# A change to a kernel

A Trainium2 kernel in raw Bass. Each change is traced through the code before it is run; then its result is given, and at the end why.

## The inputs

The reference program's inputs, by name, type and shape:

~~~text
x: float32 [6250, 256]
src: int32 [100000]
dst: int32 [100000]
edge_type_16: int32 [100000]
edge_weight: float32 [100000]
edge_weight1: float32 [100000, 1]
L0_gnn_weight: float32 [256, 256]
L0_gnn_bias: float32 [256]
L1_gnn_weight: float32 [16, 256, 256]
L1_gnn_gate_weight: float32 [16, 256, 1]
L2_gnn_W: float32 [256, 256]
L2_gnn_att: float32 [1, 4, 128]
L2_gnn_b: float32 [256]
L3_gnn_W: float32 [256, 8, 32]
L3_gnn_att_src: float32 [8, 32]
L3_gnn_att_dst: float32 [8, 32]
L3_gnn_bias: float32 [256]
~~~

## The kernel

This version passes the check below. Parts that the changes do not touch are left out, as marked.

~~~python
from contextlib import ExitStack, contextmanager
import concourse.bass as bass
from concourse import mybir
F32 = mybir.dt.float32
I32 = mybir.dt.int32
BF16 = mybir.dt.bfloat16
ALU = mybir.AluOpType
ACT = mybir.ActivationFunctionType
AX = mybir.AxisListType
RMAX = bass.bass_isa.ReduceOp.max
P = 128
N, E, F, R = 6250, 100000, 256, 16
NT = (N + P - 1) // P
NP = NT * P
LAST = N - (NT - 1) * P
# ... lines 16 to 18 left out
NSR = SC * P
# ... lines 20 to 23 left out
H = 8
C = F // H
W = F + 2 * H
# ... lines 27 to 29 left out
class Chain:
    def __init__(self, eng, sem, n=0):
        self.eng, self.sem, self.n = eng, sem, n
    def __call__(self, ins):
        self.n = self.n + 1
        ins.then_inc(self.sem, 1)
        self.eng.wait_ge(self.sem, self.n)
@contextmanager
def semaphores(nc, prefix):
    held = []
    def sem(name):
        held.append(nc.alloc_semaphore(name=prefix + name))
        return held[-1]
    yield sem
    nc.clear_and_free_semaphores(held)
    nc.all_engine_barrier()
def freed(eng, sem, value):
    if not isinstance(value, int) or value > 0:
        eng.wait_ge(sem, value)
# ... lines 49 to 63 left out
    _, values = nc.values_load_multi_w_load_instructions(
        t["tile_row"][0:1, span(b * G, G)], engines=(eng.engine,), min_val=0, max_val=NT - 1,
        skip_runtime_bounds_check_because="a step's tile counts at most NT - 1 tile ends")
# ... lines 67 to 74 left out
def flat(ap):
    return ap.rearrange("a b -> (a b)")
def prepare(nc, t, ins):
    ctx = ExitStack()
    with ctx:
        def sb(name, shape, dt=F32):
            return ctx.enter_context(nc.sbuf_tensor("prep_" + name, shape, dt))
        sem = ctx.enter_context(semaphores(nc, "prep_"))
# ... lines 83 to 98 left out
        here, before = sb("here", [P, NSR]), sb("before", [P, NSR])
# ... lines 100 to 102 left out
        ps = [ctx.enter_context(nc.psum_tensor(f"prep_ps{i}", [P, 1024], F32)) for i in range(2)]
# ... lines 104 to 111 left out
        with nc.Block() as block:
# ... lines 113 to 168 left out
            def _(pool):
# ... lines 170 to 184 left out
                nc.gpsimd.affine_select(out=t["ident"][:, :], in_=t["ident"][:, :], compare_op=ALU.not_equal, fill=1.0,
                                        base=0, pattern=[[-1, P]], channel_multiplier=1).then_inc(s["consts"], 1)
                nc.gpsimd.affine_select(out=t["earlier"][:, :], in_=t["ones"][:, :], compare_op=ALU.is_gt, fill=0.0,
                                        base=0, pattern=[[-1, P]], channel_multiplier=1).then_inc(s["consts"], 1)
                v = t["valid"][:, (NT - 1) * H:NT * H]
                nc.gpsimd.affine_select(out=v, in_=v, compare_op=ALU.is_ge, fill=-BIG,
                                        base=LAST - 1, pattern=[[0, H]], channel_multiplier=-1).then_inc(s["consts"], 1)
# ... lines 192 to 199 left out
            def _(dve):
# ... lines 201 to 237 left out
                for k in range(FIELDS):
                    dve.wait_ge(s["turned"], k + 1)
                    v = t["edges"][:, :, k]
                    nc.vector.tensor_copy(v[:, 0:512], ps[k % 2][:, 0:512]).then_inc(s["taken"], 1)
                    nc.vector.tensor_copy(v[:, 512:NSR], ps[k % 2][:, 512:NSR]).then_inc(s["taken"], 1)
            @block.tensor
            def _(pe):
                pe.wait_ge(s["ready_t"], 1)
                nb = NB // BP
                nc.tensor.matmul(pc[:, 0:NT - 1], t["ones"][0:nb, :], count[0:nb, :], start=True, stop=True).then_inc(s["counted"], 1)
                pe.wait_ge(s["steps_ready"], 1)
                nc.tensor.transpose(pc[0:SC, 256:256 + P], tile_of[:, :], t["ident"][:, :]).then_inc(s["tile_t"], 1)
                pe.wait_ge(s["split_min"], 2)
                pe.wait_ge(s["tile_c"], 1)
                for k in range(2):
                    freed(pe, s["split_t"], k)
                    nc.tensor.transpose(pc[0:SC, 384:384 + P], split[:, k, :], t["ident"][:, :]).then_inc(s["split_p"], 1)
                pe.wait_ge(s["ready_t"], 2)
                for k in range(FIELDS):
                    if k >= 2:
                        pe.wait_ge(s["taken"], 2 * (k - 1))
                    for c in range(SC):
                        last = nc.tensor.transpose(ps[k % 2][:, c * P:(c + 1) * P], rows[k][:, c, :], t["ident"][:, :])
# ... lines 261 to 267 stand in the diff
        def sb(n, shape, dt=F32):
            return ctx.enter_context(nc.sbuf_tensor(name + n, shape, dt))
# ... lines 270 to 276 stand in the diff
            w = sb("w", [P, 2, F])
        stats = sb("stats", [P, NT, 6])
        mean, diff, var, std = (sb(n, [P, NT]) for n in ("mean", "diff", "var", "std"))
        rstd, shift = sb("rstd", [P, NT]), sb("shift", [P, NT])
        eps = sb("eps", [P, 1])
        h = sb("h", [P, 2, F])
        hT = sb("hT", [P, 2, 2, P])
        pT = [ctx.enter_context(nc.psum_tensor(name + f"pT{i}", [P, 512], F32)) for i in range(2)]
        if layer == 1:
            gate_w, gate, msg = sb("gate_w", [P, 2, R]), sb("gate", [P, 2, R]), sb("msg", [P, 2, R, F])
            pm = [ctx.enter_context(nc.psum_tensor(name + f"pm{i}", [P, 512], F32)) for i in range(4)]
            pg = [ctx.enter_context(nc.psum_tensor(name + f"pg{i}", [P, 512], F32)) for i in range(2)]
        else:
            pm = [ctx.enter_context(nc.psum_tensor(name + f"pm{i}", [P, 512], F32)) for i in range(2)]
# ... lines 291 to 297 stand in the diff
        weights_in, eps_set, chain, stat_done = sem("weights_in"), sem("eps_set"), sem("chain"), sem("stat_done")
        var_ready, std_ready, scale_ready = sem("var_ready"), sem("std_ready"), sem("scale_ready")
        normed, turned, copied, prod, taken, written = (both(n) for n in ("normed", "turned", "copied", "prod", "taken", "written"))
# ... lines 301 to 307 stand in the diff
                second(it, 0)
                first(it + 1, 0)
                second(it, 1)
            first(0, 0)
            pair(0)
            with eng.Fori(1, NT // 2) as it:
                pair(it)
            second(NT // 2, 0)
        def pipeline_two(eng, first, between, second):
            def pair(it, last=False):
# ... lines 318 to 320 left out
                if not last:
# ... lines 322 to 330 left out
            pair(NT // 2 - 1, last=True)
            second(NT // 2, 0)
        with nc.Block() as block:
            @block.sync
            def _(sp):
                if layer == 1:
                    for c in range(2):
                        sp.dma_start(w[:, c, :].rearrange("p (r o) -> p r o", r=R),
                                     ins[weight][:, c * P:(c + 1) * P, :].rearrange("r p o -> p r o")).then_inc(weights_in, 16)
                    with nc.allow_non_contiguous_dma(reason="small gate weights"):
# ... lines 341 to 356 stand in the diff
                        for slot in range(4):
                            sp.wait_ge(emptied[slot], it * 4 + (2 * par + 2))
                        sp.dma_start(t["msg_table"].rearrange("(r t p) f -> t p r f", r=R, p=P)[at(i)].rearrange("a p r f -> (a p) r f"),
                                     msg[:, par, :, :]).then_inc(written[par], 16)
                    if attention:
                        sp.wait_ge(scored[par], it + 1)
                        sp.dma_start(t["head_table"].rearrange("(t p) f -> t p f", p=P)[at(i)].rearrange("a p f -> (a p) f"),
                                     row[:, par, 0:F + H]).then_inc(written[par], 16)
                if layer == 0:
                    sp.wait_ge(zero_set, 1)
                    for a in t["sums"]:
                        sp.dma_start(a.rearrange("(t p) f -> p t f", p=P), zero[:, :].unsqueeze(1).to_broadcast([P, NT + 1, F])).then_inc(written[0], 16)
                    sp.wait_ge(written[0], 16 * K0)
                if layer:
                    store(0, 0)
                    store(0, 1)
                    with sp.Fori(1, NT // 2) as it:
                        store(it, 0)
                        store(it, 1)
# ... lines 376 to 381 stand in the diff
                act.wait_ge(var_ready, 1)
                nc.scalar.activation(std[:, :], var[:, :], ACT.Sqrt, bias=eps[:, 0:1]).then_inc(std_ready, 1)
                act.wait_ge(scale_ready, 1)
                def norm(it, par):
                    i = it * 2 + par
                    freed(act, turned[par], it)
                    nc.scalar.activation(h[:, par, :], t["x"][:, at(i), :].rearrange("p a f -> p (a f)"), ACT.Relu,
                                         bias=shift[:, at(i)], scale=rstd[:, at(i)]).then_inc(normed[par], 1)
                def copy(it, par):
                    freed(act, prod[par], it)
                    act.wait_ge(turned[par], it + 1)
                    nc.scalar.copy(hT[:, par, :, :].rearrange("p c n -> p (c n)"), pT[par][:, 0:F]).then_inc(copied[par], 1)
                def take(it, par):
                    i = it * 2 + par
                    if layer == 1:
                        act.wait_ge(gate_prod[par], it + 1)
                        freed(act, written[par], it * 16)
                        nc.scalar.activation(gate[:, par, :], pg[par][:, 0:R], ACT.Sigmoid).then_inc(taken[par], 1)
                        act.wait_ge(taken[par], it + 1)
                        for p in range(1, pairs, 2):
                            slot = p % 4
                            act.wait_ge(filled[slot], it * 4 + (2 * par + p // 4 + 1))
                            for r in range(2):
                                last = nc.scalar.activation(msg[:, par, 2 * p + r, :], pm[slot][:, r * F:(r + 1) * F], ACT.Copy,
                                                            scale=gate[:, par, 2 * p + r:2 * p + r + 1])
                            last.then_inc(emptied[slot], 1)
                        return
                    act.wait_ge(prod[par], it + 1)
# ... lines 410 to 417 left out
            def _(dve):
# ... lines 419 to 422 left out
                with dve.Fori(0, NT // 7) as c:
                    for k in range(7):
                        i = c * 7 + k
                        nc.vector.bn_stats(stats[:, at(i), :].rearrange("p a s -> p (a s)"),
                                           t["x"][:, at(i), :].rearrange("p a f -> p (a f)")).then_inc(stat_done, 1)
                dve.wait_ge(stat_done, NT)
                link(nc.vector.tensor_tensor(mean[:, :], stats[:, :, 1], stats[:, :, 4], ALU.add))
                link(nc.vector.tensor_tensor(diff[:, :], stats[:, :, 1], stats[:, :, 4], ALU.subtract))
                link(nc.vector.tensor_tensor(var[:, :], stats[:, :, 2], stats[:, :, 5], ALU.add))
                link(nc.vector.tensor_tensor(diff[:, :], diff[:, :], diff[:, :], ALU.mult))
                link(nc.vector.tensor_scalar_mul(diff[:, :], diff[:, :], 0.25))
                nc.vector.scalar_tensor_tensor(var[:, :], var[:, :], 1.0 / F, diff[:, :], ALU.mult, ALU.add).then_inc(var_ready, 1)
                dve.wait_ge(std_ready, 1)
                link(nc.vector.reciprocal(rstd[:, :], std[:, :]))
                nc.vector.scalar_tensor_tensor(shift[:, :], mean[:, :], -0.5, rstd[:, :], ALU.mult, ALU.mult).then_inc(scale_ready, 1)
                dve.wait_ge(weights_in, 16 * (4 if layer == 1 else n_weights))
                def copy(it, par):
                    if layer == 1:
                        freed(dve, filled[3], it * 4 + (2 * par - 2))
                    else:
                        freed(dve, prod[par], it)
                    dve.wait_ge(turned[par], it + 1)
                    nc.vector.tensor_copy(hT[:, par, :, :].rearrange("p c n -> p (c n)"), pT[par][:, 0:F]).then_inc(copied[par], 1)
                def finish(it, par):
                    i = it * 2 + par
                    if layer == 1:
                        dve.wait_ge(taken[par], it + 1)
                        for p in range(0, pairs, 2):
                            slot = p % 4
                            dve.wait_ge(filled[slot], it * 4 + (2 * par + p // 4 + 1))
                            nc.vector.tensor_tensor(msg[:, par, 2 * p:2 * p + 2, :], pm[slot][:, :].rearrange("p (r f) -> p r f", r=2),
                                                    gate[:, par, 2 * p:2 * p + 2].unsqueeze(2).to_broadcast([P, 2, F]), ALU.mult).then_inc(emptied[slot], 1)
# ... lines 455 to 484 stand in the diff
                def turn(it, par):
                    pe.wait_ge(normed[par], it + 1)
                    freed(pe, copied[par], it)
                    for c in range(2):
                        last = nc.tensor.transpose(pT[par][:, c * P:(c + 1) * P], h[:, par, c * P:(c + 1) * P], t["ident"][:, :])
                    last.then_inc(turned[par], 1)
                def multiply(it, par):
                    pe.wait_ge(copied[par], it + 1)
                    if layer != 1:
                        freed(pe, taken[par], it)
                        for c in range(2):
                            last = nc.tensor.matmul(pm[par][:, 0:F], hT[:, par, c, :], w[:, c, :], start=c == 0, stop=c == 1)
                        last.then_inc(prod[par], 1)
                        return
                    freed(pe, taken[par], it)
                    for c in range(2):
                        last = nc.tensor.matmul(pg[par][:, 0:R], hT[:, par, c, :], gate_w[:, c, :], start=c == 0, stop=c == 1)
                    last.then_inc(gate_prod[par], 1)
                    for p in range(pairs):
                        slot = p % 4
                        freed(pe, emptied[slot], it * 4 + (2 * par + p // 4))
                        for c in range(2):
                            last = nc.tensor.matmul(pm[slot][:, :], hT[:, par, c, :], w[:, c, p * 2 * F:(p + 1) * 2 * F], start=c == 0, stop=c == 1)
                        last.then_inc(filled[slot], 1)
                pipeline(pe, turn, multiply)
def scatter_edges(nc, t, ins):
    name = "e0_"
    ctx = ExitStack()
    with ctx:
        def sb(n, shape, dt=F32):
            return ctx.enter_context(nc.sbuf_tensor(name + n, shape, dt))
        sem = ctx.enter_context(semaphores(nc, name))
        def both(n):
            return [sem(n + "0"), sem(n + "1")]
        srow = sb("srow", [P, 2, G, P])
        stage = sb("stage", [P, 2, G, FIELDS])
        S, M = sb("S", [P, 2, G, P]), sb("M", [P, 2, G, P])
        SM = sb("SM", [P, 2, G, P])
# ... lines 523 to 525 left out
        p_sm = [ctx.enter_context(nc.psum_tensor(name + f"psm{i}", [P, 4, P], F32)) for i in range(2)]
        p_sum = [ctx.enter_context(nc.psum_tensor(name + f"psum{i}", [P, 2, F], F32)) for i in range(4)]
        rows_in = both("rows_in")
        added = [sem(f"added{k}") for k in range(K0)]
        chain, pace, made, indexed = (sem(n) for n in ("chain", "pace", "made", "indexed"))
        sm_done, sm_copied, sum_done, sum_copied = (sem(n) for n in ("sm_done", "sm_copied", "sum_done", "sum_copied"))
        LINKS = 4
        with nc.Block() as block:
            @block.sync
            def _(sp):
                def load(it, u):
                    b = it * 2 + u
                    freed(sp, made, b - 1)
                    sp.dma_start(srow[:, u, :, :].rearrange("p g e -> p (g e)"),
                                 flat(t["src_step"][span(b * G, G), :]).partition_broadcast(P)).then_inc(rows_in[u], 16)
                batches(sp, load, 2)
            @block.vector
            def _(dve):
                def batch(it, u):
# ... lines 545 to 554 left out
                    for g in range(G):
                        last = nc.vector.scalar_tensor_tensor(unused[:, g, :], srow[:, u, g, :], stage[:, u, g, SRC:SRC + 1],
# ... lines 557 to 582 left out
                                                    t["agg"][:, bass.ds(tile[g], 1), 0:F].rearrange("p a f -> p (a f)"), start=True, stop=True)
# ... lines 584 to 615 left out
    TC = 7
    ctx = ExitStack()
    with ctx:
        part = ctx.enter_context(nc.sbuf_tensor("f0_part", [P, 2, K0, TC, F], F32))
        bias = ctx.enter_context(nc.sbuf_tensor("f0_bias", [P, F], F32))
        sem = ctx.enter_context(semaphores(nc, "f0_"))
        bias_in, parts_in, part_used, chain = sem("bias_in"), [sem("parts_in0"), sem("parts_in1")], sem("part_used"), sem("chain")
        with nc.Block() as block:
            @block.sync
            def _(sp):
                sp.dma_start(bias[:, :], ins["L0_gnn_bias"].partition_broadcast(P)).then_inc(bias_in, 16)
                for c in range(NT // TC):
                    freed(sp, part_used, c - 1)
                    for k in range(K0):
                        rows = t["sums"][k][c * TC * P:(c + 1) * TC * P, :]
                        sp.dma_start(part[:, c % 2, k, :, :], rows.rearrange("(t p) f -> p t f", p=P)).then_inc(parts_in[c % 2], 16)
            @block.vector
            def _(dve):
                link = Chain(dve, chain)
                dve.wait_ge(bias_in, 16)
                for c in range(NT // TC):
                    x, some = t["x"][:, c * TC:(c + 1) * TC, :], part[:, c % 2]
                    link(nc.vector.tensor_tensor(x, x, bias[:, :].unsqueeze(1).to_broadcast([P, TC, F]), ALU.add))
                    dve.wait_ge(parts_in[c % 2], (c // 2 + 1) * 16 * K0)
                    link(nc.vector.tensor_tensor(some[:, 0:2], some[:, 0:2], some[:, 2:4], ALU.add))
                    link(nc.vector.tensor_tensor(some[:, 0], some[:, 0], some[:, 1], ALU.add))
                    nc.vector.tensor_tensor(x, x, some[:, 0], ALU.add).then_inc(part_used, 1)
def relation_edges(nc, t, ins):
    name = "e1_"
    ctx = ExitStack()
    with ctx:
        def sb(n, shape, dt=F32):
            return ctx.enter_context(nc.sbuf_tensor(name + n, shape, dt))
        sem = ctx.enter_context(semaphores(nc, name))
        U = 4
        stage = sb("stage", [P, 2, G, FIELDS])
        S = sb("S", [P, 2, G, P])
        index = sb("index", [P, U, G], I32)
        rows = sb("rows", [P, U, G, F])
        p_sum = [ctx.enter_context(nc.psum_tensor(name + f"psum{i}", [P, 2, F], F32)) for i in range(4)]
# ... lines 656 to 660 left out
            def _(pool):
                def batch(it, u):
                    b = it * U + u
                    pool.wait_ge(indexed, b + 1)
                    freed(pool, sum_done, (b - (U - 1)) * 4)
                    pool.sem_inc(pace, 1)
                    for g in range(G):
                        nc.gpsimd.indirect_dma_start(rows[:, u, g, :], None, t["msg_table"][:, :],
                                                     bass.IndirectOffsetOnAxis(ap=index[:, u, g:g + 1], axis=0)).then_inc(gathered[u][g], 16)
                batches(pool, batch, U)
# ... lines 671 to 697 left out
                        row = t["agg"][:, bass.ds(tile[g], 1), 0:F].rearrange("p a f -> p (a f)")
# ... lines 699 to 712 left out
            def _(pe):
                def batch(it, u):
                    b = it * U + u
                    pe.wait_ge(made, b + 1)
                    for g in range(G):
                        if g % 2 == 0:
                            freed(pe, added, ((b - 1) * G + (g + 2)) * 2)
                        pe.wait_ge(gathered[u][g], it * 16 + 16)
                        last = nc.tensor.matmul(p_sum[g // 2][:, g % 2, :], S[:, u % 2, g, :], rows[:, u, g, :], start=True, stop=True)
                        if g % 2:
                            last.then_inc(sum_done, 1)
                batches(pe, batch, U)
def attention_edges(nc, t, ins, layer):
    name = f"a{layer}_"
    leaky = layer == 3
    ctx = ExitStack()
    with ctx:
        def sb(n, shape, dt=F32):
            return ctx.enter_context(nc.sbuf_tensor(name + n, shape, dt))
        def bank(n):
            return ctx.enter_context(nc.psum_tensor(name + n, [P, 512], F32))
        sem = ctx.enter_context(semaphores(nc, name))
        U = 4
        HG = H * G
        J = G + 1
        HJ = H * J
# ... lines 739 to 747 left out
        turned = sb("turned", [P, 2, H, J])
        up, top = sb("up", [HJ, P]), sb("top", [HJ, P])
# ... lines 750 to 757 left out
        scale = sb("scale", [P, H])
# ... lines 759 to 774 left out
        with nc.Block() as block:
            @block.sync
            def _(sp):
                def load(it, u):
                    b = it * U + u
                    freed(sp, s["scanned"], b - 1)
                    sp.dma_start(new_dst[:, u % 2, :], t["flag_rows"][span(b, 1)].rearrange("a h g e -> (a h g) e")).then_inc(new_in[u % 2], 16)
                    if leaky:
                        freed(sp, s["st_made"], b)
                        sp.dma_start(loc_row[:, :], flat(t["loc_step"][span(b * G, G), :]).partition_broadcast(P)).then_inc(loc_in, 16)
                batches(sp, load, U)
            @block.gpsimd
            def _(pool):
                nc.gpsimd.memset(rows[:, :, :, F:W], 0.0).then_inc(s["rows_set"], 1)
                pool.wait_ge(s["rows_set"], 1)
                def batch(it, u):
                    b = it * U + u
                    pool.wait_ge(s["indexed"], b + 1)
                    for g in range(G):
                        freed(pool, s["sum_done"], (b - U) * G + (g + 1))
                        pool.sem_inc(s["pace"], 1)
                        nc.gpsimd.indirect_dma_start(rows[:, u, g, 0:F + H], None, t["head_table"][:, :],
                                                     bass.IndirectOffsetOnAxis(ap=index[:, u, g:g + 1], axis=0)).then_inc(gathered[u], 16)
                batches(pool, batch, U)
# ... lines 799 to 922 left out
                        nc.vector.tensor_tensor(here, v, tops, ALU.subtract).then_inc(s["z_ready"], 1)
                        dve.wait_ge(s["raised"], b + 1)
                        nc.vector.tensor_tensor(z[0:1, 0, HG:], z[0:1, 0, HG:], top0, ALU.subtract).then_inc(s["z_ready"], 1)
# ... lines 926 to 943 left out
                    nc.vector.tensor_tensor(z[0:1, 0, HG:], z[0:1, 0, HG:], z[0:1, 1, HG:], ALU.min).then_inc(s["z_ready"], 1)
                    dve.wait_ge(s["z_ready"], b * 2 + 1)
                    nc.vector.tensor_tensor(z[:, 0, :], z[:, 0, :], z[:, 1, :], ALU.subtract).then_inc(s["z_ready"], 1)
# ... lines 947 to 962 left out
                        here = t["agg"][:, bass.ds(tile[g], 1), :].rearrange("p a f -> p (a f)")
# ... lines 964 to 970 left out
                            nc.vector.tensor_tensor(here[:, V], here[:, V], scale[:, :], ALU.mult).then_inc(s["old_scaled"], 1)
# ... lines 972 to 1030 left out
            def _(pe):
                def turn(it, u):
                    pe.wait_ge(s["packed"], it * U + u + 1)
                    pe.sem_inc(s["turn_pace"], 1)
                    nc.tensor.transpose(p_turn, turned[:, u % 2, :, :].rearrange("p h g -> p (h g)"), t["ident"][:, :]).then_inc(s["turned"], 1)
                def dst_scores(it, u, tile):
# ... lines 1037 to 1040 left out
                    for g in range(G):
                        last = nc.tensor.matmul(p_a[:, g * 3 * H:(g + 1) * 3 * H], ST[:, g * P:(g + 1) * P],
# ... lines 1043 to 1048 left out
                    nc.tensor.transpose(p_last, up[:, P - 1:P], t["ident"][0:HJ, 0:HJ])
                    nc.tensor.transpose(p_first, top[:, 0:1], t["ident"][0:HJ, 0:HJ]).then_inc(s["ends_turned"], 1)
# ... lines 1051 to 1054 left out
                    nc.tensor.transpose(p_carried[:, 0:1], flat1(join_up[:, u % 2, :, :]), t["ident"][0:1, 0:1])
                    nc.tensor.transpose(p_carried[:, 1:2], join_down[:, 1:HJ + 1], t["ident"][0:1, 0:1]).then_inc(s["carried_done"], 1)
# ... lines 1057 to 1060 left out
                    nc.tensor.transpose(p_top, top[:, :], t["ident"][0:HJ, 0:HJ]).then_inc(s["top_done"], 1)
# ... lines 1062 to 1075 left out
                def batch(it, u):
# ... lines 1077 to 1088 left out
                    if exists(b + 3):
                        turn(*ahead(it, u, 3))
                turn(0, 0)
                if leaky:
                    pe.wait_ge(s["split_off"], 5)
                for u in range(2):
                    turn_ends(0, u)
                    turn_joined(0, u)
                    if leaky:
                        dst_scores(0, u, tiles_of(nc, pe, t, u))
# ... lines 1099 to 1174 stand in the diff
    with ctx:
        bias = ctx.enter_context(nc.sbuf_tensor("f3_bias", [P, F], F32))
        inv = ctx.enter_context(nc.sbuf_tensor("f3_inv", [P, NT, H], F32))
        sem = ctx.enter_context(semaphores(nc, "f3_"))
        bias_in, chain, finished, stored = sem("bias_in"), sem("chain"), sem("finished"), sem("stored")
        with nc.Block() as block:
            @block.sync
            def _(sp):
                sp.dma_start(bias[:, :], ins["L3_gnn_bias"].partition_broadcast(P)).then_inc(bias_in, 16)
                for c in range(NT // TC):
                    sp.wait_ge(finished, c + 1)
                    full = min(TC, NT - 1 - c * TC)
                    rows = slice(c * TC * P, (c * TC + full) * P)
                    sp.dma_start(out[rows, :].rearrange("(t p) f -> p t f", p=P), t["x"][:, c * TC:c * TC + full, :]).then_inc(stored, 16)
                sp.dma_start(out[(NT - 1) * P:N, :], t["x"][0:LAST, NT - 1, :]).then_inc(stored, 16)
                sp.wait_ge(stored, 16 * (NT // TC + 1))
            @block.vector
            def _(dve):
                link = Chain(dve, chain)
                link(nc.vector.tensor_scalar_add(inv[:, :, :], t["agg"][:, :, F:F + H], 1e-16))
                link(nc.vector.reciprocal(inv[:, :, :], inv[:, :, :]))
                dve.wait_ge(bias_in, 16)
                for c in range(NT // TC):
                    some = slice(c * TC, (c + 1) * TC)
                    feats, x = t["agg"][:, some, 0:F], t["x"][:, some, :]
                    by_head = feats.rearrange("p t (h c) -> p t h c", h=H)
                    link(nc.vector.tensor_tensor(by_head, by_head, inv[:, some, :].unsqueeze(3).to_broadcast([P, TC, H, C]), ALU.mult))
                    link(nc.vector.tensor_tensor(feats, feats, bias[:, :].unsqueeze(1).to_broadcast([P, TC, F]), ALU.add))
                    nc.vector.scalar_tensor_tensor(x, feats, 0.0, x, ALU.max, ALU.add).then_inc(finished, 1)
def program(nc, ins, out):
    ctx = ExitStack()
    with ctx:
        def sb(name, shape, dt=F32):
            return ctx.enter_context(nc.sbuf_tensor(name, shape, dt))
        def dram(name, shape, dt=F32):
            return nc.dram_tensor(name, shape, dt, kind="Internal").ap()
        t = {
# ... lines 1212 to 1216 left out
            "ones": sb("ones", [P, P]), "ident": sb("ident", [P, P]), "earlier": sb("earlier", [P, P]),
# ... lines 1218 to 1226 left out
        t["agg"] = sb("agg", [P, NT, W])
        t["dst_score"], t["src_score"] = sb("dst_score", [P, NT, H]), sb("src_score", [P, NT, H])
        t["msg_table"] = dram("msg_table", (R * NP, F))
        t["sums"] = [dram(f"sums{k}", (NP + P, F)) for k in range(K0)]
        t["head_table"] = dram("head_table", (NP, F + H))
        prepare(nc, t, ins)
        nodes(nc, t, ins, 0)
        scatter_edges(nc, t, ins)
        finish_scatter(nc, t, ins)
        nodes(nc, t, ins, 1)
# ... lines 1237 to 1244 stand in the diff
          "L1_gnn_weight", "L1_gnn_gate_weight", "L2_gnn_W", "L2_gnn_att", "L2_gnn_b", "L3_gnn_W",
          "L3_gnn_att_src", "L3_gnn_att_dst", "L3_gnn_bias"]
def kernel(**inputs):
    import numpy as np
    import concourse.bacc as bacc
    from concourse.bass_utils import run_bass_kernel_spmd
    nc = bacc.Bacc("TRN2", target_bir_lowering=False, num_devices=1)
    arrays, ins = {}, {}
    for name in INPUTS:
        a = np.ascontiguousarray(inputs[name])
        arrays[f"in_{name}"] = a
        ins[name] = nc.dram_tensor(f"in_{name}", a.shape, mybir.dt.from_np(a.dtype), kind="ExternalInput").ap()
    out = nc.dram_tensor("result", (N, F), F32, kind="ExternalOutput").ap()
    program(nc, ins, out)
    return run_bass_kernel_spmd(nc, [arrays], core_ids=[0]).results[0]["result"]
~~~

## The check

Each version is built for the chip and then run in the instruction-level simulator with its race detector on. The run must end, and the outputs must be finite and agree with the reference within bounds. A version can fail by a data race, a semaphore race, a deadlock, NaN or inf, wrong values, a read of memory that it has not written, or a refusal by the build. The simulator fills memory that was never written with NaN and refuses most reads of bytes that still belong to an earlier tile.

## Change 1, to the kernel above

~~~diff
--- before.py
+++ after.py
@@ -261,7 +261,7 @@
                     last.then_inc(s["turned"], 1)
 def nodes(nc, t, ins, layer):
     name = f"n{layer}_"
-    attention = layer >= 2
+    attention = layer == 2
     pairs = R // 2 if layer == 1 else 0
     ctx = ExitStack()
     with ctx:
@@ -270,7 +270,7 @@
         sem = ctx.enter_context(semaphores(nc, name))
         def both(n):
             return [sem(n + "0"), sem(n + "1")]
-        weight = {0: "L0_gnn_weight", 1: "L1_gnn_weight", 2: "L2_gnn_W", 3: "L3_gnn_W"}[layer]
+        weight = {0: "L0_gnn_weight", 1: "L1_gnn_weight", 2: "L2_gnn_W"}[layer]
         if layer == 1:
             w = t["agg"][:, :, :].rearrange("p t f -> p (t f)")[:, 0:2 * R * F].rearrange("p (c o) -> p c o", c=2)
         else:
@@ -291,7 +291,8 @@
         if layer == 0:
             zero, zero_set = sb("zero", [P, F]), sem("zero_set")
         if attention:
-            heads = 4 if layer == 2 else H
+            heads = 4
+            bias, bias_in, biased = sb("bias", [P, F]), sem("bias_in"), sem("biased")
             att = sb("att", [P, 2, F])
             row = sb("row", [P, 2, W])
             act_h, weighed, score = sb("act_h", [P, F]), sb("weighed", [P, 2, F]), sb("score", [P, 2, H])
@@ -301,7 +302,7 @@
         gate_prod, scored = both("gate_prod"), both("scored")
         filled = [sem(f"filled{i}") for i in range(4)]
         emptied = [sem(f"emptied{i}") for i in range(4)]
-        n_weights = {0: 1, 1: 2, 2: 3, 3: 3}[layer]
+        n_weights = {0: 1, 1: 2, 2: 3}[layer]
         def pipeline(eng, first, second):
             def pair(it):
                 first(it, 1)
@@ -341,16 +342,13 @@
                         for c in range(2):
                             sp.dma_start(gate_w[:, c, :], ins["L1_gnn_gate_weight"][:, c * P:(c + 1) * P, 0].rearrange("r p -> p r")).then_inc(weights_in, 16)
                 else:
-                    src = ins[weight] if layer != 3 else ins[weight].rearrange("f h d -> f (h d)")
-                    sp.dma_start(w[:, :, :], src.rearrange("(c p) o -> p c o", p=P)).then_inc(weights_in, 16)
+                    sp.dma_start(w[:, :, :], ins[weight].rearrange("(c p) o -> p c o", p=P)).then_inc(weights_in, 16)
                 if layer == 2:
                     a = ins["L2_gnn_att"]
                     for k in range(2):
                         sp.dma_start(att[:, k, :].rearrange("p (h d) -> p h d", h=4),
                                      a[0, :, k * 64:(k + 1) * 64].partition_broadcast(P)).then_inc(weights_in, 16)
-                if layer == 3:
-                    for k, n in enumerate(("L3_gnn_att_src", "L3_gnn_att_dst")):
-                        sp.dma_start(att[:, k, :], flat(ins[n]).partition_broadcast(P)).then_inc(weights_in, 16)
+                    sp.dma_start(bias[:, :], ins["L2_gnn_b"].partition_broadcast(P)).then_inc(bias_in, 16)
                 def store(it, par):
                     i = it * 2 + par
                     if layer == 1:
@@ -376,6 +374,15 @@
                     store(NT // 2, 0)
                     sp.wait_ge(written[0], 16 * (NT // 2 + 1))
                     sp.wait_ge(written[1], 16 * (NT // 2))
+            if attention:
+                @block.gpsimd
+                def _(pool):
+                    pool.wait_ge(bias_in, 16)
+                    for i in range(NT):
+                        pool.wait_ge(normed[i % 2], i // 2 + 1)
+                        last = nc.gpsimd.tensor_tensor(t["x"][:, i, :], t["x"][:, i, :], bias[:, :], ALU.add)
+                    last.then_inc(biased, 1)
+                    pool.wait_ge(biased, 1)
             @block.scalar
             def _(act):
                 act.wait_ge(eps_set, 1)
@@ -455,30 +462,27 @@
                     if attention:
                         dve.wait_ge(taken[par], it + 1)
                         feats = row[:, par, 0:F]
-                        base = 5 if layer == 2 else 3
-                        k0 = (it * 2 + par) * base + n_links
+                        k0 = (it * 2 + par) * 5 + n_links
                         k = 0
                         def step(ins_):
                             nonlocal k
                             k += 1
                             ins_.then_inc(chain, 1)
                             dve.wait_ge(chain, k0 + k)
-                        if layer == 2:
-                            step(nc.vector.scalar_tensor_tensor(act_h[:, :], feats, 0.2, feats, ALU.mult, ALU.max))
-                            feats = act_h[:, :]
+                        step(nc.vector.scalar_tensor_tensor(act_h[:, :], feats, 0.2, feats, ALU.mult, ALU.max))
+                        feats = act_h[:, :]
                         step(nc.vector.tensor_tensor(weighed[:, :, :], feats.unsqueeze(1).to_broadcast([P, 2, F]), att[:, :, :], ALU.mult))
                         step(nc.vector.reduce_sum(score[:, :, 0:heads], weighed[:, :, :].rearrange("p k (h d) -> p k h d", h=heads), AX.X))
                         rep = H // heads
                         dup = [score[:, k_, 0:heads].unsqueeze(2).to_broadcast([P, heads, rep]) for k_ in range(2)]
                         here = at(i)
                         nc.vector.tensor_copy(t["dst_score"][:, here, :].rearrange("p a (h r) -> p (a h) r", r=rep), dup[1]).then_inc(chain, 1)
-                        if layer == 2:
-                            nc.vector.tensor_copy(t["src_score"][:, here, :].rearrange("p a (h r) -> p (a h) r", r=rep), dup[0]).then_inc(chain, 1)
+                        nc.vector.tensor_copy(t["src_score"][:, here, :].rearrange("p a (h r) -> p (a h) r", r=rep), dup[0]).then_inc(chain, 1)
                         nc.vector.tensor_copy(row[:, par, F:F + H].rearrange("p (h r) -> p h r", r=rep), dup[0]).then_inc(scored[par], 1)
                 n_links = link.n
                 pipeline(dve, (lambda it, par: None) if attention else copy, finish)
                 if attention:
-                    dve.wait_ge(chain, n_links + NT * (5 if layer == 2 else 3))
+                    dve.wait_ge(chain, n_links + NT * 5)
             @block.tensor
             def _(pe):
                 pe.wait_ge(weights_in, 16 * (4 if layer == 1 else n_weights))
@@ -1099,76 +1103,187 @@
                     turn_maxima(0, u)
                     turn(0, u + 1)
                 batches(pe, batch, U)
-def finish_global(nc, t, ins):
+def middle(nc, t, ins):
+    TC = 7
+    NC = NT // TC
+    RR = 4
     ctx = ExitStack()
     with ctx:
         def sb(n, shape, dt=F32):
-            return ctx.enter_context(nc.sbuf_tensor("f2_" + n, shape, dt))
-        sem = ctx.enter_context(semaphores(nc, "f2_"))
-        h = sb("h", [P, NT, F])
-        bias = sb("bias", [P, F])
+            return ctx.enter_context(nc.sbuf_tensor("m_" + n, shape, dt))
+        def bank(n):
+            return ctx.enter_context(nc.psum_tensor("m_" + n, [P, 512], F32))
+        sem = ctx.enter_context(semaphores(nc, "m_"))
+        def both(n):
+            return [sem(n + "0"), sem(n + "1")]
+        old_h = sb("old_h", [P, 2, TC, F])
         m, own, q, top, low = (sb(n, [P, NT, H]) for n in ("m", "own", "q", "top", "low"))
         best, best_all, part, inv = (sb(n, [P, H]) for n in ("best", "best_all", "part", "inv"))
-        pz = ctx.enter_context(nc.psum_tensor("f2_pz", [P, 512], F32))
-        h_in, bias_in, chain, best_ready, all_ready, exp_in, exp_out, part_ready, z_ready = (
-            sem(n) for n in ("h_in", "bias_in", "chain", "best_ready", "all_ready", "exp_in", "exp_out", "part_ready", "z_ready"))
+        w, att, folded = sb("w", [P, 2, W]), sb("att", [P, 2, F]), sb("folded", [P, 2, F])
+        stats = sb("stats", [P, 2, TC, 6])
+        mean, diff, var, std = (sb(n, [P, TC]) for n in ("mean", "diff", "var", "std"))
+        rstd, shift, eps = sb("rstd", [P, NT]), sb("shift", [P, NT]), sb("eps", [P, 1])
+        h, hT, row = sb("h", [P, 2, F]), sb("hT", [P, 2, 2, P]), sb("row", [P, RR, W])
+        pz = bank("pz")
+        pT, pm = [bank(f"pT{i}") for i in range(2)], [bank(f"pm{i}") for i in range(2)]
+        names = ["chain", "best_ready", "all_ready", "exp_in", "exp_out", "part_ready", "z_ready", "own_set", "old_scaled", "old_used",
+                 "w_in", "att_in", "folds", "folds_set", "eps_set", "stat_done", "var_ready", "std_ready", "scale_ready", "dst_set"]
+        s = {n: sem(n) for n in names}
+        h_in = both("h_in")
+        normed, turned, copied, prod, taken = (both(n) for n in ("normed", "turned", "copied", "prod", "taken"))
+        stored = [sem(f"stored{k}") for k in range(RR)]
         everywhere = [P, NT, H]
+        head_rows = t["head_table"].rearrange("(t p) f -> p t f", p=P)
+        def chunk(c):
+            return slice(c * TC, (c + 1) * TC)
         with nc.Block() as block:
             @block.sync
             def _(sp):
-                sp.dma_start(h[:, :, :], t["head_table"].rearrange("(t p) f -> p t f", p=P)[:, :, 0:F]).then_inc(h_in, 16)
-                sp.dma_start(bias[:, :], ins["L2_gnn_b"].partition_broadcast(P)).then_inc(bias_in, 16)
+                def load(c):
+                    freed(sp, s["old_used"], c - 1)
+                    sp.dma_start(old_h[:, c % 2, :, :], head_rows[:, chunk(c), 0:F]).then_inc(h_in[c % 2], 16)
+                load(0)
+                sp.dma_start(w[:, :, 0:F], ins["L3_gnn_W"].rearrange("f h d -> f (h d)").rearrange("(c p) o -> p c o", p=P)).then_inc(s["w_in"], 16)
+                for k, n in enumerate(("L3_gnn_att_src", "L3_gnn_att_dst")):
+                    sp.dma_start(att[:, k, :], flat(ins[n]).partition_broadcast(P)).then_inc(s["att_in"], 16)
+                load(1)
+                for i in range(NT):
+                    if i % TC == 0 and i // TC + 2 < NC:
+                        load(i // TC + 2)
+                    sp.wait_ge(taken[i % 2], i // 2 + 1)
+                    sp.dma_start(head_rows[:, i, :], row[:, i % RR, 0:F + H]).then_inc(stored[i % RR], 16)
+                for k in range(RR):
+                    sp.wait_ge(stored[k], 16 * ((NT - k + RR - 1) // RR))
             @block.vector
             def _(dve):
-                link = Chain(dve, chain)
+                link = Chain(dve, s["chain"])
                 agg, x = t["agg"], t["x"]
                 den, tail = agg[:, :, F:F + H], agg[:, :, F + H:W]
+                def by_head(x_):
+                    return x_.rearrange("p t (h c) -> p t h c", h=H)
+                heads = [P, TC, H, C]
+                def spread(some):
+                    return some.unsqueeze(3).to_broadcast(heads)
                 link(nc.vector.tensor_scalar(m[:, :, :], den, 0.0, -BIG, ALU.is_equal, ALU.mult))
                 link(nc.vector.tensor_tensor(m[:, :, :], m[:, :, :], tail, ALU.add))
                 link(nc.vector.tensor_tensor(top[:, :, :], m[:, :, :], t["src_score"][:, :, :], ALU.max))
                 link(nc.vector.tensor_tensor(m[:, :, :], m[:, :, :], top[:, :, :], ALU.subtract))
-                nc.vector.tensor_tensor(own[:, :, :], t["src_score"][:, :, :], top[:, :, :], ALU.subtract).then_inc(exp_in, 1)
+                nc.vector.tensor_tensor(own[:, :, :], t["src_score"][:, :, :], top[:, :, :], ALU.subtract).then_inc(s["exp_in"], 1)
                 link(nc.vector.tensor_tensor(q[:, :, :], top[:, :, :], t["dst_score"][:, :, :], ALU.add))
                 link(nc.vector.tensor_tensor(q[:, :, :], q[:, :, :], t["valid"][:, :].rearrange("p (t h) -> p t h", h=H), ALU.add))
-                nc.vector.tensor_reduce(best[:, :], q[:, :, :].rearrange("p t h -> p h t"), AX.X, ALU.max).then_inc(best_ready, 1)
-                dve.wait_ge(all_ready, 1)
-                nc.vector.tensor_tensor(q[:, :, :], q[:, :, :], best_all[:, :].unsqueeze(1).to_broadcast(everywhere), ALU.subtract).then_inc(exp_in, 1)
-                dve.wait_ge(exp_out, 3)
+                nc.vector.tensor_reduce(best[:, :], q[:, :, :].rearrange("p t h -> p h t"), AX.X, ALU.max).then_inc(s["best_ready"], 1)
+                nc.vector.memset(eps[:, :], 1e-5).then_inc(s["eps_set"], 1)
+                dve.wait_ge(s["w_in"], 16)
+                dve.wait_ge(s["att_in"], 32)
+                for c in range(2):
+                    link(nc.vector.tensor_tensor(folded[:, :, :], w[:, c, 0:F].unsqueeze(1).to_broadcast([P, 2, F]), att[:, :, :], ALU.mult))
+                    link(nc.vector.reduce_sum(w[:, c, F:W].rearrange("p (k h) -> p k h", k=2), folded[:, :, :].rearrange("p k (h d) -> p k h d", h=H), AX.X))
+                nc.vector.memset(low[:, 0, 0:1], 0.0).then_inc(s["folds_set"], 1)
+                dve.wait_ge(s["all_ready"], 1)
+                nc.vector.tensor_tensor(q[:, :, :], q[:, :, :], best_all[:, :].unsqueeze(1).to_broadcast(everywhere), ALU.subtract).then_inc(s["exp_in"], 1)
+                dve.wait_ge(s["exp_out"], 3)
+                dve.wait_ge(s["folds_set"], 1)
                 link(nc.vector.tensor_tensor(low[:, :, :], den, m[:, :, :], ALU.mult))
                 link(nc.vector.tensor_tensor(low[:, :, :], low[:, :, :], own[:, :, :], ALU.add))
                 link(nc.vector.tensor_tensor(low[:, :, :], low[:, :, :], q[:, :, :], ALU.mult))
-                nc.vector.reduce_sum(part[:, :], low[:, :, :].rearrange("p t h -> p h t"), AX.X).then_inc(part_ready, 1)
-                dve.wait_ge(z_ready, 1)
+                nc.vector.reduce_sum(part[:, :], low[:, :, :].rearrange("p t h -> p h t"), AX.X).then_inc(s["part_ready"], 1)
+                dve.wait_ge(s["z_ready"], 1)
                 link(nc.vector.reciprocal(inv[:, :], pz[:, 0:H]))
                 link(nc.vector.tensor_tensor(q[:, :, :], q[:, :, :], inv[:, :].unsqueeze(1).to_broadcast(everywhere), ALU.mult))
+                nc.vector.tensor_tensor(own[:, :, :], own[:, :, :], q[:, :, :], ALU.mult).then_inc(s["own_set"], 1)
                 link(nc.vector.tensor_tensor(m[:, :, :], m[:, :, :], q[:, :, :], ALU.mult))
-                link(nc.vector.tensor_tensor(own[:, :, :], own[:, :, :], q[:, :, :], ALU.mult))
-                def by_head(x_):
-                    return x_.rearrange("p t (h c) -> p t h c", h=H)
-                heads = [P, NT, H, C]
-                feats = agg[:, :, 0:F]
-                dve.wait_ge(h_in, 16)
-                dve.wait_ge(bias_in, 16)
-                link(nc.vector.tensor_tensor(by_head(feats), by_head(feats), m[:, :, :].unsqueeze(3).to_broadcast(heads), ALU.mult))
-                link(nc.vector.tensor_tensor(by_head(h[:, :, :]), by_head(h[:, :, :]), own[:, :, :].unsqueeze(3).to_broadcast(heads), ALU.mult))
-                link(nc.vector.tensor_tensor(h[:, :, :], h[:, :, :], feats, ALU.add))
-                link(nc.vector.tensor_tensor(h[:, :, :], h[:, :, :], bias[:, :].unsqueeze(1).to_broadcast([P, NT, F]), ALU.add))
-                link(nc.vector.tensor_tensor(x[:, :, :], x[:, :, :], h[:, :, :], ALU.add))
+                for c in range(NC):
+                    some = chunk(c)
+                    feats, xs, st = agg[:, some, 0:F], x[:, some, :], stats[:, c % 2, :, :]
+                    link(nc.vector.tensor_tensor(by_head(feats), by_head(feats), spread(m[:, some, :]), ALU.mult))
+                    link(nc.vector.tensor_tensor(xs, xs, feats, ALU.add))
+                    dve.wait_ge(s["old_scaled"], c + 1)
+                    nc.vector.tensor_tensor(xs, xs, old_h[:, c % 2, :, :], ALU.add).then_inc(s["old_used"], 1)
+                    dve.wait_ge(s["old_used"], c + 1)
+                    for k in range(TC):
+                        nc.vector.bn_stats(st[:, k, :], x[:, c * TC + k, :]).then_inc(s["stat_done"], 1)
+                    dve.wait_ge(s["stat_done"], (c + 1) * TC)
+                    freed(dve, s["std_ready"], c)
+                    link(nc.vector.tensor_tensor(diff[:, :], st[:, :, 1], st[:, :, 4], ALU.subtract))
+                    nc.vector.tensor_tensor(mean[:, :], st[:, :, 1], st[:, :, 4], ALU.add)
+                    link(nc.vector.tensor_tensor(var[:, :], st[:, :, 2], st[:, :, 5], ALU.add))
+                    link(nc.vector.scalar_tensor_tensor(diff[:, :], diff[:, :], 0.25, diff[:, :], ALU.mult, ALU.mult))
+                    nc.vector.scalar_tensor_tensor(var[:, :], var[:, :], 1.0 / F, diff[:, :], ALU.mult, ALU.add).then_inc(s["var_ready"], 1)
+                    dve.wait_ge(s["std_ready"], c + 1)
+                    link(nc.vector.reciprocal(rstd[:, some], std[:, :]))
+                    nc.vector.scalar_tensor_tensor(shift[:, some], mean[:, :], -0.5, rstd[:, some], ALU.mult, ALU.mult).then_inc(s["scale_ready"], 1)
             @block.gpsimd
             def _(pool):
-                pool.wait_ge(best_ready, 1)
-                nc.gpsimd.partition_all_reduce(best_all[:, :], best[:, :], P, RMAX).then_inc(all_ready, 1)
+                pool.wait_ge(s["best_ready"], 1)
+                nc.gpsimd.partition_all_reduce(best_all[:, :], best[:, :], P, RMAX).then_inc(s["all_ready"], 1)
+                pool.wait_ge(s["own_set"], 1)
+                def scale_old(c):
+                    pool.wait_ge(h_in[c % 2], 16 * (c // 2 + 1))
+                    old = old_h[:, c % 2, :, :].rearrange("p t (h c) -> p t h c", h=H)
+                    nc.gpsimd.tensor_tensor(old, old, own[:, chunk(c), :].unsqueeze(3).to_broadcast([P, TC, H, C]), ALU.mult).then_inc(s["old_scaled"], 1)
+                scale_old(0)
+                scale_old(1)
+                for c in range(NC):
+                    for i in range(c * TC, (c + 1) * TC):
+                        pool.wait_ge(taken[i % 2], i // 2 + 1)
+                        nc.gpsimd.tensor_copy(t["dst_score"][:, i, :], row[:, i % RR, F + H:W]).then_inc(s["dst_set"], 1)
+                        if i == c * TC + 3 and c + 2 < NC:
+                            scale_old(c + 2)
+                pool.wait_ge(s["dst_set"], NT)
             @block.scalar
             def _(act):
-                act.wait_ge(exp_in, 1)
-                nc.scalar.activation(m[:, :, :], m[:, :, :], ACT.Exp).then_inc(exp_out, 1)
-                nc.scalar.activation(own[:, :, :], own[:, :, :], ACT.Exp).then_inc(exp_out, 1)
-                act.wait_ge(exp_in, 2)
-                nc.scalar.activation(q[:, :, :], q[:, :, :], ACT.Exp).then_inc(exp_out, 1)
+                act.wait_ge(s["exp_in"], 1)
+                nc.scalar.activation(m[:, :, :], m[:, :, :], ACT.Exp).then_inc(s["exp_out"], 1)
+                nc.scalar.activation(own[:, :, :], own[:, :, :], ACT.Exp).then_inc(s["exp_out"], 1)
+                act.wait_ge(s["exp_in"], 2)
+                nc.scalar.activation(q[:, :, :], q[:, :, :], ACT.Exp).then_inc(s["exp_out"], 1)
+                act.wait_ge(s["eps_set"], 1)
+                def take(i):
+                    act.wait_ge(prod[i % 2], i // 2 + 1)
+                    if i >= RR:
+                        act.wait_ge(stored[i % RR], 16 * (i // RR))
+                        act.wait_ge(s["dst_set"], i - RR + 1)
+                    nc.scalar.copy(row[:, i % RR, :], pm[i % 2][:, 0:W]).then_inc(taken[i % 2], 1)
+                def copy(i):
+                    freed(act, prod[i % 2], i // 2)
+                    act.wait_ge(turned[i % 2], i // 2 + 1)
+                    nc.scalar.copy(hT[:, i % 2, :, :].rearrange("p c n -> p (c n)"), pT[i % 2][:, 0:F]).then_inc(copied[i % 2], 1)
+                for i in range(NT):
+                    if i % TC == 0:
+                        act.wait_ge(s["var_ready"], i // TC + 1)
+                        nc.scalar.activation(std[:, :], var[:, :], ACT.Sqrt, bias=eps[:, 0:1]).then_inc(s["std_ready"], 1)
+                        act.wait_ge(s["scale_ready"], i // TC + 1)
+                    freed(act, turned[i % 2], i // 2)
+                    nc.scalar.activation(h[:, i % 2, :], t["x"][:, i, :], ACT.Relu, bias=shift[:, i:i + 1], scale=rstd[:, i:i + 1]).then_inc(normed[i % 2], 1)
+                    if i >= 1:
+                        copy(i - 1)
+                    if i >= 2:
+                        take(i - 2)
+                copy(NT - 1)
+                take(NT - 2)
+                take(NT - 1)
             @block.tensor
             def _(pe):
-                pe.wait_ge(part_ready, 1)
-                nc.tensor.matmul(pz[:, 0:H], t["ones"][:, :], part[:, :], start=True, stop=True).then_inc(z_ready, 1)
+                pe.wait_ge(s["part_ready"], 1)
+                nc.tensor.matmul(pz[:, 0:H], t["ones"][:, :], part[:, :], start=True, stop=True).then_inc(s["z_ready"], 1)
+                def turn(i):
+                    pe.wait_ge(normed[i % 2], i // 2 + 1)
+                    freed(pe, copied[i % 2], i // 2)
+                    for c in range(2):
+                        last = nc.tensor.transpose(pT[i % 2][:, c * P:(c + 1) * P], h[:, i % 2, c * P:(c + 1) * P], t["ident"][:, :])
+                    last.then_inc(turned[i % 2], 1)
+                def multiply(i):
+                    pe.wait_ge(copied[i % 2], i // 2 + 1)
+                    freed(pe, taken[i % 2], i // 2)
+                    for c in range(2):
+                        last = nc.tensor.matmul(pm[i % 2][:, 0:W], hT[:, i % 2, c, :], w[:, c, :], start=c == 0, stop=c == 1)
+                    last.then_inc(prod[i % 2], 1)
+                pe.wait_ge(s["folds_set"], 1)
+                turn(0)
+                for i in range(1, NT):
+                    turn(i)
+                    multiply(i - 1)
+                multiply(NT - 1)
 def finish_local(nc, t, ins, out):
     TC = 7
     ctx = ExitStack()
@@ -1237,8 +1352,7 @@
         relation_edges(nc, t, ins)
         nodes(nc, t, ins, 2)
         attention_edges(nc, t, ins, 2)
-        finish_global(nc, t, ins)
-        nodes(nc, t, ins, 3)
+        middle(nc, t, ins)
         attention_edges(nc, t, ins, 3)
         finish_local(nc, t, ins, out)
 INPUTS = ["x", "src", "dst", "edge_type_16", "edge_weight", "edge_weight1", "L0_gnn_weight", "L0_gnn_bias",
~~~

### Trace

1. The hunks in order.
 - `nodes`: `attention = layer == 2`; layer 3 goes from the weight and count dictionaries. New SBUF `bias` [P, F], new semaphores `bias_in`, `biased`.
 - `nodes` sync: the layer-3 loads go; a load of `L2_gnn_b` on `bias_in` comes.
 - `nodes` gpsimd: a new stream adds `bias` into `t["x"]`, tile by tile.
 - `nodes` vector: `k0` and the last chain count become a constant 5 per tile.
 - `middle` replaces `finish_global` and `nodes(…, 3)`: `old_h` (2 slots), `row` (4 slots), `w` widened to W = 272 columns, five PSUM banks, 36 semaphores.
 - `program`: one call in place of two.

2. Bias in `nodes`. Is x overwritten before a reader is done? Tile i is read by `bn_stats` and by the ACT `norm`. The pool line is `pool.wait_ge(normed[i % 2], i // 2 + 1)`. i = 0 needs normed[0] = 1, i = 1 needs normed[1] = 1, i = 48 needs normed[0] = 25; even tiles number 25, odd 24, so each value is reached. ACT reaches `norm` after `scale_ready`, hence after `stat_done` NT. Both readers are closed. `bias_in` receives one DMA and is waited for at 16. `biased` sits on the last add only; each Q7 core takes instructions in order and the adds touch distinct tiles, so the last completion covers the earlier ones. The printed x users of layer 2 read the old x only through `norm`.

3. Counts in `nodes`. Weights for layer 2: w once, att twice, 48; `n_weights` is 3. Chain: three steps plus two copies per tile, 5; the final count is n_links + 49·5. Agrees.

4. Front of `middle` on DVE. m and own get their first `exp_in`: the m subtract is linked before own's increment, so both are ready. ACT gives `exp_out` 1, 2, then 3 after q; DVE waits for 3 before using any. The folds are new: `w[:, c, 0:F]` times `att`, reduced over d = 32 into `w[:, c, F:W]` as [P, 2, 8]. Who writes these bytes first? DMAs, waited for by `w_in` 16 and `att_in` 32 (two loads, all of that semaphore). Columns 256–263 get k = 0 (src), 264–271 k = 1 (dst). By linearity h·(W·att) equals the old score, with rounding only. PE waits for `folds_set`, raised by the memset after the linked folds. `low` is rewritten after `dve.wait_ge(s["folds_set"], 1)`.

5. The sum. Old: x + feats·m + h·own + bias, with m and own multiplied by q. New: bias in step 2, then the same two terms. `own_set` is raised by the own·q product, and only then does pool read own.

6. `old_h` slots. load(0) and load(1) need no wait; load(2), at i = 0, waits for `old_used` 1, when chunk 0 has left slot 0. load(6), at i = 28, waits for 5, chunk 4 out of slot 0. `h_in[0]` targets 16, 32, 48, 64: each next DMA follows the use of the last, so two never mix. Pool scales c + 2 at i = 7c + 3, and DVE waits for `old_scaled` c + 1.

7. Does a store of new rows overtake a load of old rows in `head_table`? Tile i's store waits for `taken`, thus for its chunk's norm, thus for `old_scaled`, thus for `h_in` of that chunk. Later chunks read other rows. The DMA skill page says the full completion count means landed data, and that is what pool waits for. Closed.

8. Statistics. `diff` becomes (diff·0.25)·diff, the same value as before. `mean` is not linked, but the linked `var` follows it on DVE's FIFO. The Trainium skill warns that VectorE's drain alone does not make a read after write safe; here the chain wait on the later `var`, then the `std_ready` wait, stand before `shift` reads `mean`. rstd is linked before `shift`. `var` is reused after `freed(dve, s["std_ready"], c)`. ACT writes `std` for c + 1 after `var_ready` c + 2, past the linked reciprocal.

9. Tile pipeline. ACT trip i: norm(i), copy(i − 1), take(i − 2). PE: turn(i), multiply(i − 1). i = 2: norm waits for turned[0] 1; copy(1) for turned[1] 1; take(0) for prod[0] 1. PE reaches multiply(0) after turn(1), whose normed[1] came in trip 1, and copied[0] 1 also came in trip 1. i = 7: norm waits for `var_ready` 2; DVE's chunk 1 needs `old_scaled` 2, given by the early scale_old(1), and `std_ready` 1. Last: copy(48), take(47), take(48) meet multiply(47) and multiply(48); multiply(48) waits for taken[0] 24, take(46), done in trip 48. No cycle.

10. Could the row ring close a cycle? take(4) waits for stored[0] 16 and `dst_set` 1. sp stores tile 0 after load(2), which needs `old_used` 1, already given before any norm. Pool copies tile 0 on taken[0] 1. At pool's i = 3, scale_old(2) waits for `h_in[0]` 32, issued at sp's i = 0. At sp's i = 7, load(3) needs `old_used` 2, which hangs on `std_ready` 1, given in trip 0. Chunk 2 at trip 14 needs `old_scaled` 3, past taken of tile 3, trip 5. The same spacing holds later. Final waits: k = 0 gives 13·16, k = 1 to 3 give 12·16; 49 stores.

11. Banks and operands. Five banks: pz, pT0, pT1, pm0, pm1. PE writes pT[i % 2] after `copied`, pm[i % 2] after `taken`; ACT reads after `turned` and `prod`. The PSUM skill page treats any two engines on one bank and quadrant as a collision; each handover has a semaphore. N = 272 fits one bank. In the new code Pool touches only SBUF: x, bias, best, best_all, old_h, own, row, dst_score. Its 4-D multiply has three free dims, the middle ones regular. `old_h` takes 14,336 bytes where h took 50,176; space shrinks.

12. `dst_score` is written by pool after `taken`, past DVE's linked read into q; `dst_set` 49 closes it. Does removing layer 3's `nodes` take away a reset of `agg`? Its printed lines have none; lines 410–417, 419–422 and the resets in attention are left out, so this remains unproved.

13. Weighing: no fault followed from the lines. The riskiest new access is the overwrite of `head_table` beside reloads of its old rows, closed by `pool.wait_ge(h_in[c % 2], 16 * (c // 2 + 1))` through `old_scaled` to `taken`. A residue lies in the unseen lines. The forecast is a pass.

Verdict before the run: it passes the check (chance of passing: 86 in 100).

### Result

The version passed the check. It also gave the right result on a Trainium2 chip.

## Why change 1 passed

A near version deadlocked:

~~~text
DeadlockException: Deadlock detected!
simulate(): machine quiescent with 27 timeline(s) still parked — deadlock:
  core 0 I-11029: parked on SemWait { wait: SyncWait { sync_type: semaphore, id: 131, ant_name: Some("m_taken1"), wait_mode: sem_ge_imm, wait_value: Some(3), wait_reg: None }, receive_overhead_ns: 0 }
  core 0 I-11237: parked on SemWait { wait: SyncWait { sync_type: semaphore, id: 108, ant_name: Some("m_old_scaled"), wait_mode: sem_ge_imm, wait_value: Some(3), wait_reg: None }, receive_overhead_ns: 7 }
[cut]
~~~

From that version to this one:

~~~diff
--- before.py
+++ after.py
@@ -1149,5 +1149,5 @@
                 load(1)
                 for i in range(NT):
-                    if i % TC == TC - 1 and i // TC + 2 < NC:
+                    if i % TC == 0 and i // TC + 2 < NC:
                         load(i // TC + 2)
                     sp.wait_ge(taken[i % 2], i // 2 + 1)
@@ -1228,5 +1228,5 @@
                         pool.wait_ge(taken[i % 2], i // 2 + 1)
                         nc.gpsimd.tensor_copy(t["dst_score"][:, i, :], row[:, i % RR, F + H:W]).then_inc(s["dst_set"], 1)
-                        if i == c * TC and c + 2 < NC:
+                        if i == c * TC + 3 and c + 2 < NC:
                             scale_old(c + 2)
                 pool.wait_ge(s["dst_set"], NT)
~~~

The easiest place to break is the loop through the four-slot `row` ring. `act.wait_ge(s["dst_set"], i - RR + 1)` ties ACT to Pool, Pool waits in `scale_old(c + 2)` for a load, and sync issues that load between waits on `taken`.

In the near version Pool entered `scale_old(2)` at tile 0, with `dst_set` at 1, and waited for `h_in[0]` at 32. Sync would issue load(2) only at i = 6. take(5) needs `dst_set` 2, so `taken[1]` never reached 3. That is the printed wait on `m_taken1` at 3: sync's wait for tile 5, one trip short of the load. DVE's chunk 2 waits for `old_scaled` 3, the other printed line. That the parked ids are sync and DVE is read from these values.

Here `if i % TC == 0 and i // TC + 2 < NC:` issues load(2) before sync's first `taken` wait; it needs only `old_used` 1. `if i == c * TC + 3 and c + 2 < NC:` lets Pool release four `row` slots first. By the counts either edit alone opens this cycle (not run). The rule, that blocked streams hold all their later work, comes from the code and the message.

The trace in hindsight. The forecast was right. Step 10 decided it: it set load(2) at sync's i = 0 against Pool's `scale_old(2)` at tile 3, and its counts hold (`dst_set` 1 for take(4), `old_used` 2 for load(3), 13·16 and 12·16 stores). Step 13 ranked the `head_table` overwrite as riskiest; the near run points at step 10's ring.

Step 2 is false where it says "read the old x only through `norm`": `bn_stats` reads x too, and the same step had already ordered it before the add.

Step 12 rested on left-out lines. The simulator pass and the right result on the chip settle its doubt about an `agg` reset for this version.

To carry over. When loads are moved into a loop that also waits on a small ring's progress, count for each blocked stream how many ring slots it has released and whether the load it needs is issued before the wait that needs those slots.
